# A change to a kernel

A Trainium2 kernel in Tile. Each change is traced through the code before it is run; then its result is given, and at the end why.

## The inputs

The reference program's inputs, by name, type and shape:

~~~text
L0_attn_x: float32 [4, 512, 256]
L0_attn_wq: float32 [2048, 256]
L0_attn_wk: float32 [512, 256]
L0_attn_wv: float32 [512, 256]
L0_attn_wo: float32 [256, 2048]
L0_attn_key_weights: float32 [16]
L0_ffn_router_w: float32 [256, 8]
L0_ffn_router_b: float32 [8]
L0_ffn_expert_w: float32 [8, 256, 256]
L0_ffn_expert_b: float32 [8, 256]
L0_ffn_proj_w: float32 [256, 256]
L0_ffn_proj_b: float32 [256]
L0_ffn_norm_w: float32 [256]
~~~

## The kernel

This version passes the check below.

~~~python
import math
from contextlib import ExitStack
import concourse.bass as bass
import concourse.tile as tile
from concourse import mybir
from concourse.masks import make_causal_mask, make_identity
from concourse._compat import with_exitstack
F32 = mybir.dt.float32
AF = mybir.ActivationFunctionType
ALU = mybir.AluOpType
AX = mybir.AxisListType
P = 128
B = 4
S = 512
D = 256
H = 16
KV = 4
G = H // KV
HD = 128
E = 8
NC = D // P
NT = S // P
HALF = HD // 2
BL = 32
NB = P // BL
LN_EPS = 1e-5
RMS_EPS = 1e-6
LOWEST = -3.0e38
@with_exitstack
def macaron_kernel(ctx: ExitStack, tc: tile.TileContext, x, wq, wk, wv, wo, key_weights, router_w, router_b,
                   expert_w, expert_b, proj_w, proj_b, norm_w, cos, sin, ramp, out):
    nc = tc.nc
    const = ctx.enter_context(tc.tile_pool(name="const", bufs=1))
    work = ctx.enter_context(tc.tile_pool(name="work", bufs=2))
    small = ctx.enter_context(tc.tile_pool(name="small", bufs=3))
    psum = ctx.enter_context(tc.tile_pool(name="psum", bufs=2, space=bass.MemoryType.PSUM))
    xs = [const.tile([P, NT, D], F32, tag=f"x{b}", name=f"x{b}") for b in range(B)]
    rw = const.tile([P, NC, E], F32, tag="rw", name="rw")
    rb = const.tile([P, E], F32, tag="rb", name="rb")
    rmp = const.tile([P, E], F32, tag="rmp", name="rmp")
    ew = const.tile([P, NC, E * D], F32, tag="ew", name="ew")
    eb = const.tile([P, E * D], F32, tag="eb", name="eb")
    pw = const.tile([P, NC, D], F32, tag="pw", name="pw")
    pb = const.tile([P, D], F32, tag="pb", name="pb")
    nw = const.tile([P, D], F32, tag="nw", name="nw")
    wq_sb = const.tile([P, NC, H * HD], F32, tag="wq", name="wq_sb")
    wk_sb = const.tile([P, NC, KV * HD], F32, tag="wk", name="wk_sb")
    wv_sb = const.tile([P, NC, KV * HD], F32, tag="wv", name="wv_sb")
    wo_sb = const.tile([P, H, D], F32, tag="wo", name="wo_sb")
    kws = const.tile([P, H], F32, tag="kws", name="kws")
    cos_sb = const.tile([P, S], F32, tag="cos", name="cos_sb")
    sin_sb = const.tile([P, S], F32, tag="sin", name="sin_sb")
    def load_x(b):
        nc.sync.dma_start(xs[b], x[b * S : (b + 1) * S, :].rearrange("(t p) d -> p t d", p=P))
    load_x(0)
    nc.scalar.dma_start(rw, router_w.rearrange("(c p) e -> p c e", p=P))
    nc.scalar.dma_start(rb, router_b.partition_broadcast(P))
    nc.scalar.dma_start(rmp, ramp.partition_broadcast(P))
    ew_v = ew.rearrange("p c (e f) -> p c e f", f=D)
    for j in range(4):
        for c in range(NC):
            nc.sync.dma_start(
                ew_v[:, c, 2 * j : 2 * j + 2, :],
                expert_w[2 * j : 2 * j + 2, c * P : (c + 1) * P, :].rearrange("e p f -> p e f"),
            )
    nc.scalar.dma_start(eb, expert_b.rearrange("e f -> (e f)").partition_broadcast(P))
    nc.scalar.dma_start(pw, proj_w.rearrange("(c p) f -> p c f", p=P))
    nc.scalar.dma_start(pb, proj_b.partition_broadcast(P))
    nc.scalar.dma_start(nw, norm_w.partition_broadcast(P))
    for b in range(1, B):
        load_x(b)
    nc.sync.dma_start(wk_sb, wk.rearrange("(c p) n -> p c n", p=P))
    nc.sync.dma_start(wv_sb, wv.rearrange("(c p) n -> p c n", p=P))
    nc.sync.dma_start(cos_sb, cos)
    nc.sync.dma_start(sin_sb, sin)
    nc.sync.dma_start(kws, key_weights.partition_broadcast(P))
    nc.sync.dma_start(wq_sb, wq.rearrange("(c p) n -> p c n", p=P))
    nc.sync.dma_start(wo_sb, wo)
    ident = const.tile([P, P], F32, tag="ident", name="ident")
    make_identity(nc, ident)
    mask = const.tile([P, S], F32, tag="mask", name="mask")
    nc.gpsimd.memset(mask[:, : S - P], 0.0)
    make_causal_mask(nc, mask[:, S - P :], mask_val=LOWEST)
    mhalf = const.tile([P, NT], F32, tag="mhalf", name="mhalf")
    nc.gpsimd.memset(mhalf, -0.5)
    nc.gpsimd.tensor_scalar_mul(nw, nw, 0.5)
    nc.gpsimd.tensor_scalar_mul(kws, kws, 1.0 / math.sqrt(HD))
    def layernorm(b, xn, who):
        mv = small.tile([P, NT, 2], F32, tag="mv", name=f"mv_{who}")
        rstd = small.tile([P, NT], F32, tag="rstd", name=f"rstd_{who}")
        for t in range(NT):
            st = small.tile([P, nc.vector.BN_STATS_DIM], F32, tag="st", name=f"st_{who}_{t}")
            nc.vector.bn_stats(st, xs[b][:, t, :])
            nc.vector.bn_aggr(mv[:, t, :], st)
        nc.gpsimd.tensor_scalar_add(rstd, mv[:, :, 1], LN_EPS)
        nc.gpsimd.tensor_tensor(rstd, rstd, mhalf, ALU.pow)
        for t in range(NT):
            nc.vector.tensor_scalar(
                xn[:, t, :], xs[b][:, t, :], mv[:, t, 0:1], rstd[:, t : t + 1], ALU.subtract, ALU.mult
            )
    def transposed(xn, who, tag, bufs):
        xnT = work.tile([P, NC, S], F32, tag=tag, name=f"xnT_{who}", bufs=bufs)
        for c in range(NC):
            pt = psum.tile([P, S], F32, tag="pt", name=f"ptx_{who}_{c}")
            for t in range(NT):
                nc.tensor.transpose(pt[:, t * P : (t + 1) * P], xn[:, t, c * P : (c + 1) * P], ident)
            nc.scalar.copy(xnT[:, c, :], pt)
        return xnT
    def ffn_route(f, b, within=False):
        who = f"f{f}_{b}"
        xn = work.tile([P, NT, D], F32, tag="xf", name=f"xn_{who}", bufs=1)
        layernorm(b, xn, who)
        xnT = transposed(xn, who, "xfT", 1)
        pl = psum.tile([P, NT, E], F32, tag="pj", name=f"pl_{who}")
        for t in range(NT):
            for c in range(NC):
                nc.tensor.matmul(
                    pl[:, t, :], xnT[:, c, t * P : (t + 1) * P], rw[:, c, :], start=(c == 0), stop=(c == NC - 1)
                )
        def st8(n):
            return small.tile([P, NT, E], F32, tag=n, name=f"{n}_{who}", bufs=1)
        def st1(n):
            return small.tile([P, NT], F32, tag=n, name=f"{n}_{who}", bufs=1)
        def wide(a):
            return a.unsqueeze(2).to_broadcast([P, NT, E])
        ramp_b = rmp.unsqueeze(1).to_broadcast([P, NT, E])
        def pick(values, n):
            top, last = st1(f"top{n}"), st1(f"last{n}")
            hit = st8(f"hit{n}")
            nc.vector.tensor_reduce(top, values, AX.X, ALU.max)
            nc.vector.tensor_tensor(hit, values, wide(top), ALU.is_equal)
            nc.vector.tensor_tensor(hit, hit, ramp_b, ALU.mult)
            nc.vector.tensor_reduce(last, hit, AX.X, ALU.max)
            nc.vector.tensor_tensor(hit, hit, wide(last), ALU.is_equal)
            return top, hit
        lg, rest, fw = st8("lg"), st8("rest"), st8("fw")
        nc.vector.tensor_tensor(lg, pl, rb.unsqueeze(1).to_broadcast([P, NT, E]), ALU.add)
        top1, hit1 = pick(lg, 1)
        nc.vector.scalar_tensor_tensor(rest, hit1, LOWEST, lg, ALU.mult, ALU.add)
        top2, hit2 = pick(rest, 2)
        e2, w1 = st1("e2"), st1("w1")
        nc.vector.tensor_tensor(e2, top2, top1, ALU.subtract)
        nc.scalar.activation(e2, e2, AF.Exp)
        nc.vector.tensor_scalar_add(w1, e2, 1.0)
        nc.vector.reciprocal(w1, w1)
        if within:
            nc.vector.tensor_scalar_mul(w1, w1, 0.5)
        nc.vector.tensor_tensor(e2, e2, w1, ALU.mult)
        nc.vector.tensor_tensor(hit1, hit1, wide(w1), ALU.mult)
        nc.vector.tensor_tensor(hit2, hit2, wide(e2), ALU.mult)
        nc.vector.tensor_tensor(fw, hit1, hit2, ALU.add)
        for t in range(NT):
            nc.gpsimd.tensor_tensor(xn[:, t, :], xn[:, t, :], pb, ALU.add)
        return xn, xnT, fw
    def ffn_experts(f, b, t, routed, within):
        _, xnT, fw = routed
        who = f"f{f}_{b}_{t}"
        acc = work.tile([P, D], F32, tag="acc", name=f"acc_{who}")
        for j in range(E // 2):
            ph = psum.tile(
                [P, 2 * D], F32, tag="pt" if within else "sc", name=f"ph_{who}_{j}", bufs=2 if within else 3
            )
            for c in range(NC):
                nc.tensor.matmul(
                    ph, xnT[:, c, t * P : (t + 1) * P], ew[:, c, 2 * j * D : (2 * j + 2) * D],
                    start=(c == 0), stop=(c == NC - 1),
                )
            h = work.tile([P, 2 * D], F32, tag="h", name=f"h_{who}_{j}")
            nc.vector.tensor_tensor(h, ph, eb[:, 2 * j * D : (2 * j + 2) * D], ALU.add)
            s = work.tile([P, 2 * D], F32, tag="tb", name=f"s_{who}_{j}", bufs=3)
            if within:
                nc.scalar.activation(s, h, AF.Tanh, scale=0.5)
                nc.vector.scalar_tensor_tensor(s, s, 1.0, h, ALU.add, ALU.mult)
            else:
                nc.scalar.activation(s, h, AF.Silu)
            for i in range(2):
                e = 2 * j + i
                if e == 0:
                    nc.vector.tensor_scalar_mul(acc, s[:, :D], fw[:, t, 0:1])
                else:
                    nc.vector.scalar_tensor_tensor(
                        acc, s[:, i * D : (i + 1) * D], fw[:, t, e : e + 1], acc, ALU.mult, ALU.add
                    )
        return acc
    def ffn_finish(f, b, t, routed, acc):
        xn, _, _ = routed
        who = f"f{f}_{b}_{t}"
        pt = psum.tile([P, NC, P], F32, tag="pt", name=f"ptc_{who}")
        for c in range(NC):
            nc.tensor.transpose(pt[:, c, :], acc[:, c * P : (c + 1) * P], ident)
        accT = work.tile([P, NC, P], F32, tag="accT", name=f"accT_{who}", bufs=1)
        nc.scalar.copy(accT, pt)
        po = psum.tile([P, D], F32, tag="pj", name=f"po_{who}")
        for c in range(NC):
            nc.tensor.matmul(po, accT[:, c, :], pw[:, c, :], start=(c == 0), stop=(c == NC - 1))
        y = xn[:, t, :]
        nc.vector.tensor_tensor(y, po, xn[:, t, :], ALU.add)
        sq = work.tile([P, 2 * D], F32, tag="h", name=f"sq_{who}")[:, :D]
        ms = small.tile([P, 1], F32, tag="ms", name=f"ms_{who}")
        nc.scalar.activation(sq, y, AF.Square, accum_out=ms)
        nc.gpsimd.tensor_scalar(ms, ms, 1.0 / D, RMS_EPS, ALU.mult, ALU.add)
        nc.gpsimd.tensor_tensor(ms, ms, mhalf[:, 0:1], ALU.pow)
        nc.vector.scalar_tensor_tensor(y, y, ms, nw, ALU.mult, ALU.mult)
        nc.gpsimd.tensor_tensor(xs[b][:, t, :], xs[b][:, t, :], y, ALU.add)
        if f == 1:
            r = b * S + t * P
            nc.sync.dma_start(out[r : r + P, :], xs[b][:, t, :])
    def rope(dst, ps, who, scale=None):
        tb = work.tile([P, S], F32, tag="tb", name=f"tb_{who}", bufs=3)
        lo, hi = slice(0, HALF), slice(HALF, HD)
        for o, i, table, t in ((slice(0, HD), slice(0, HD), cos_sb, dst), (lo, hi, sin_sb, tb), (hi, lo, sin_sb, tb)):
            if scale is None:
                nc.vector.tensor_tensor(t[o, :], ps[i, :], table[i, :], ALU.mult)
            else:
                nc.vector.scalar_tensor_tensor(t[o, :], ps[i, :], scale[i, :], table[i, :], ALU.mult, ALU.mult)
        nc.gpsimd.tensor_tensor(dst, dst, tb, ALU.add)
    def attn_prepare(b):
        who = f"a{b}"
        xn = work.tile([P, NT, D], F32, tag="xn", name=f"xn_{who}", bufs=1)
        layernorm(b, xn, who)
        xnT = transposed(xn, who, "xnT", 2)
        v = work.tile([P, NT, KV * HD], F32, tag="v", name=f"v_{who}")
        for t in range(NT):
            pv = psum.tile([P, KV * HD], F32, tag="pj", name=f"pv_{who}_{t}")
            for c in range(NC):
                nc.tensor.matmul(
                    pv, xnT[:, c, t * P : (t + 1) * P], wv_sb[:, c, :], start=(c == 0), stop=(c == NC - 1)
                )
            nc.scalar.copy(v[:, t, :], pv)
        return xnT, v
    def projected(xnT, w, h, who):
        ps = psum.tile([P, S], F32, tag="pj", name=f"pp_{who}")
        for c in range(NC):
            nc.tensor.matmul(
                ps, w[:, c, h * HD : (h + 1) * HD], xnT[:, c, :], start=(c == 0), stop=(c == NC - 1)
            )
        return ps
    def attn_k(b, kv, prep):
        kT = work.tile([P, S], F32, tag="kT", name=f"kT_{b}_{kv}")
        rope(kT, projected(prep[0], wk_sb, kv, f"k_{b}_{kv}"), f"k_{b}_{kv}")
        return kT
    def attn_q(b, h, prep):
        qT = work.tile([P, S], F32, tag="qT", name=f"qT_{b}_{h}", bufs=2 * G)
        rope(qT, projected(prep[0], wq_sb, h, f"q_{b}_{h}"), f"q_{b}_{h}", kws[:, h : h + 1])
        return qT
    def attn_scores(b, kv, ts, qs, kT):
        who = f"{b}_{kv}_{ts[0]}"
        run = sum(t + 1 for t in ts) * G * BL
        turned = work.tile([P, NB, NT * G * BL], F32, tag="turned", name=f"turned_{who}")
        first = 0
        for t in ts:
            n = (t + 1) * P
            nm = small.tile([P, G], F32, tag="nm", name=f"nm_{who}_{t}")
            sums = small.tile([P, G], F32, tag="sums", name=f"sums_{who}_{t}")
            place = turned[:, :, first * G * BL : (first + t + 1) * G * BL]
            prs = []
            for i in range(G):
                ps = psum.tile([P, S], F32, tag="sc", name=f"ps_{who}_{t}_{i}", bufs=3)
                nc.tensor.matmul(ps[:, :n], qs[i][:, t * P : n], kT[:, :n], start=True, stop=True)
                nc.vector.tensor_tensor_reduce(
                    out=ps[:, :n], in0=ps[:, :n], in1=mask[:, S - n :], scale=-1.0, scalar=-LOWEST,
                    op0=ALU.add, op1=ALU.min, accum_out=nm[:, i : i + 1],
                )
                pr = work.tile([P, S], F32, tag="pr", name=f"pr_{who}_{t}_{i}", bufs=5)
                nc.scalar.activation(
                    pr[:, :n], ps[:, :n], AF.Exp, bias=nm[:, i : i + 1], scale=-1.0, accum_out=sums[:, i : i + 1]
                )
                prs.append(pr)
            nc.vector.reciprocal(sums, sums)
            for i, pr in enumerate(prs):
                nc.scalar.mul(pr[:, :n], pr[:, :n], sums[:, i : i + 1])
                nc.vector.transpose(
                    place.rearrange("p c (j g q) -> p g j c q", g=G, q=BL)[:, i],
                    pr[:, :n].rearrange("p (j c k) -> p j c k", c=NB, k=BL),
                )
            first += t + 1
        prT = work.tile([P, NB, NT * G * BL], F32, tag="prT", name=f"prT_{who}")
        for a in range(NB):
            for c in range(NB):
                nc.sync.dma_start(
                    prT[c * BL : (c + 1) * BL, a, :run], turned[a * BL : (a + 1) * BL, c, :run]
                )
        return prT
    def attn_values(b, kv, ts, prT, v):
        oTs = []
        first = 0
        for t in ts:
            who = f"{b}_{kv}_{t}"
            po = psum.tile([P, G * P], F32, tag="po", name=f"pa_{who}", bufs=1)
            for j in range(t + 1):
                nc.tensor.matmul(
                    po.rearrange("p (a r) -> p a r", a=NB), v[:, j, kv * HD : (kv + 1) * HD],
                    prT[:, :, (first + j) * G * BL : (first + j + 1) * G * BL], start=(j == 0), stop=(j == t),
                )
            first += t + 1
            oT = work.tile([P, G, P], F32, tag="oT", name=f"oT_{who}")
            nc.scalar.copy(
                oT.rearrange("p g (a q) -> p g a q", a=NB), po.rearrange("p (a g q) -> p g a q", a=NB, g=G)
            )
            oTs.append((b, kv, t, oT))
        return oTs
    def attn_out(b, kv, t, oT):
        pw_ = psum.tile([P, D], F32, tag="pj", name=f"pw_{b}_{kv}_{t}")
        for i in range(G):
            nc.tensor.matmul(
                pw_, oT[:, i, :], wo_sb[:, kv * G + i, :], start=(i == 0), stop=(i == G - 1)
            )
        nc.vector.tensor_tensor(xs[b][:, t, :], pw_, xs[b][:, t, :], ALU.add)
    def ffn_steps(f, b, within):
        routed = ffn_route(f, b, within)
        yield
        late = None
        for t in range(NT):
            acc = ffn_experts(f, b, t, routed, within)
            if late is not None:
                ffn_finish(f, b, t - 1, routed, late)
            late = acc
            yield
        ffn_finish(f, b, NT - 1, routed, late)
        yield
    PARTS = ((0, 1), (2,), (3,))
    NU = KV * len(PARTS)
    groups = [(b, kv) for b in range(B) for kv in range(KV)]
    units = [(g, ts) for g in range(len(groups)) for ts in PARTS]
    prep, kTs, qTs = {}, {}, {}
    def project(g, heads):
        if g >= len(groups):
            return
        b, kv = groups[g]
        for i in heads:
            if i == 0:
                kTs[g] = attn_k(b, kv, prep[b])
            qTs[g, i] = attn_q(b, kv * G + i, prep[b])
    prTs = {}
    def score(n):
        if n < len(units):
            g, ts = units[n]
            prTs[n] = attn_scores(*groups[g], ts, [qTs[g, i] for i in range(G)], kTs[g])
    for _ in ffn_steps(0, 0, False):
        pass
    prep[0] = attn_prepare(0)
    project(0, range(G))
    score(0)
    project(1, (0,))
    score(1)
    waiting = []
    behind = []
    for n, (g, ts) in enumerate(units):
        b, kv = groups[g]
        u = n % NU
        if u == 0 and b + 1 < B:
            behind.append(ffn_steps(0, b + 1, True))
        if u == 1 and b > 0:
            behind.append(ffn_steps(1, b - 1, True))
        if u == NU // 2 + 1 and b + 1 < B:
            prep[b + 1] = attn_prepare(b + 1)
        part = PARTS.index(ts)
        project(g + (2 if part == 2 else 1), ((1, 2), (3,), (0,))[part])
        score(n + 2)
        for w in waiting:
            attn_out(*w)
        waiting = attn_values(b, kv, ts, prTs.pop(n), prep[b][1])
        while behind:
            try:
                next(behind[0])
                break
            except StopIteration:
                behind.pop(0)
    for w in waiting:
        attn_out(*w)
    for steps in behind:
        for _ in steps:
            pass
    for _ in ffn_steps(1, B - 1, False):
        pass
def kernel(**inputs):
    import numpy as np
    import concourse.bacc as bacc
    from concourse.bass_utils import run_bass_kernel_spmd
    def given(name):
        return np.asarray(inputs["L0_" + name])
    def rows(a):
        return np.ascontiguousarray(a.T)
    inv_freq = np.float32(1.0) / np.power(np.float32(10000.0), np.arange(HALF, dtype=np.float32) / np.float32(HALF))
    ang = inv_freq[:, None] * np.arange(S, dtype=np.float32)[None, :]
    cos, sin = np.cos(ang), np.sin(ang)
    arrays = {
        "x": np.ascontiguousarray(given("attn_x").reshape(B * S, D)),
        "wq": rows(given("attn_wq")),
        "wk": rows(given("attn_wk")),
        "wv": rows(given("attn_wv")),
        "wo": np.ascontiguousarray(given("attn_wo").T.reshape(H, HD, D).transpose(1, 0, 2)),
        "key_weights": given("attn_key_weights"),
        "router_w": given("ffn_router_w"),
        "router_b": given("ffn_router_b"),
        "expert_w": given("ffn_expert_w"),
        "expert_b": given("ffn_expert_b"),
        "proj_w": given("ffn_proj_w"),
        "proj_b": given("ffn_proj_b"),
        "norm_w": given("ffn_norm_w"),
        "cos": np.concatenate([cos, cos]).astype(np.float32),
        "sin": np.concatenate([sin, -sin]).astype(np.float32),
        "ramp": np.arange(E, 0, -1).astype(np.float32),
    }
    nc = bacc.Bacc("TRN2", target_bir_lowering=False, num_devices=1)
    args = [
        nc.dram_tensor(f"in_{name}_dram", a.shape, mybir.dt.from_np(a.dtype), kind="ExternalInput").ap()
        for name, a in arrays.items()
    ]
    out = nc.dram_tensor("out_0_dram", (B * S, D), F32, kind="ExternalOutput").ap()
    with tile.TileContext(nc) as tc:
        macaron_kernel(tc, *args, out)
    r = run_bass_kernel_spmd(nc, [{f"in_{name}_dram": a for name, a in arrays.items()}], core_ids=[0])
    return r.results[0]["out_0_dram"].reshape(B, S, D)
~~~

## The check

Each version is built for the chip and then run in the instruction-level simulator with its race detector on. The run must end, and the outputs must be finite and agree with the reference within bounds. A version can fail by a data race, a semaphore race, a deadlock, NaN or inf, wrong values, a read of memory that it has not written, or a refusal by the build. The simulator fills memory that was never written with NaN and refuses most reads of bytes that still belong to an earlier tile. Tile gives a tile its slot at its first write; tiles of one tag take their slots in the order in which the code first writes them, while other ready work may be reordered; a deadlock over slots is found when the kernel is built. The race detector takes semaphore waits and drains, with what follows from them, as order. Queue order serves between TensorE's matmuls and transposes, except in the row-tile case below; on another engine it does not order a compute instruction's write after an earlier compute instruction's read, whatever the distance. It also counts as data races, when nothing orders them, two engines on one PSUM bank and 32-partition quadrant, reads included; two matmuls from different row tiles of one tiling mode into one bank and quadrant; and two Pool instructions in which different Q7 cores both read or both write the same 16 partitions, the cores being counted from each operand's start partition. A wait on an engine's compute instruction covers its earlier compute instructions. Most reads of SBUF or PSUM bytes last written under another tensor's name are refused, padding included.

## Change 1, to the kernel above

~~~diff
--- before.py
+++ after.py
@@ -3,9 +3,10 @@
 import concourse.bass as bass
 import concourse.tile as tile
 from concourse import mybir
-from concourse.masks import make_causal_mask, make_identity
+from concourse.masks import make_causal_mask, make_identity, make_upper_triangular
 from concourse._compat import with_exitstack
 F32 = mybir.dt.float32
+I32 = mybir.dt.int32
 AF = mybir.ActivationFunctionType
 ALU = mybir.AluOpType
 AX = mybir.AxisListType
@@ -23,6 +24,10 @@
 HALF = HD // 2
 BL = 32
 NB = P // BL
+GB = B - 1
+NK = GB * NT
+SLOTS = 2 * NK + E - 1
+EH = E // 2
 LN_EPS = 1e-5
 RMS_EPS = 1e-6
 LOWEST = -3.0e38
@@ -34,12 +39,11 @@
     work = ctx.enter_context(tc.tile_pool(name="work", bufs=2))
     small = ctx.enter_context(tc.tile_pool(name="small", bufs=3))
     psum = ctx.enter_context(tc.tile_pool(name="psum", bufs=2, space=bass.MemoryType.PSUM))
+    dram = ctx.enter_context(tc.tile_pool(name="dram", bufs=1, space=bass.MemoryType.DRAM))
     xs = [const.tile([P, NT, D], F32, tag=f"x{b}", name=f"x{b}") for b in range(B)]
     rw = const.tile([P, NC, E], F32, tag="rw", name="rw")
     rb = const.tile([P, E], F32, tag="rb", name="rb")
     rmp = const.tile([P, E], F32, tag="rmp", name="rmp")
-    ew = const.tile([P, NC, E * D], F32, tag="ew", name="ew")
-    eb = const.tile([P, E * D], F32, tag="eb", name="eb")
     pw = const.tile([P, NC, D], F32, tag="pw", name="pw")
     pb = const.tile([P, D], F32, tag="pb", name="pb")
     nw = const.tile([P, D], F32, tag="nw", name="nw")
@@ -56,14 +60,21 @@
     nc.scalar.dma_start(rw, router_w.rearrange("(c p) e -> p c e", p=P))
     nc.scalar.dma_start(rb, router_b.partition_broadcast(P))
     nc.scalar.dma_start(rmp, ramp.partition_broadcast(P))
-    ew_v = ew.rearrange("p c (e f) -> p c e f", f=D)
-    for j in range(4):
-        for c in range(NC):
-            nc.sync.dma_start(
-                ew_v[:, c, 2 * j : 2 * j + 2, :],
-                expert_w[2 * j : 2 * j + 2, c * P : (c + 1) * P, :].rearrange("e p f -> p e f"),
-            )
-    nc.scalar.dma_start(eb, expert_b.rearrange("e f -> (e f)").partition_broadcast(P))
+    def experts(who, bias_queue):
+        ews = [work.tile([P, EH, NC, D], F32, tag="turned", name=f"ew_{who}_{i}") for i in range(2)]
+        eb = work.tile([P, E, D], F32, tag="prT", name=f"eb_{who}")
+        for j in range(4):
+            for c in range(NC):
+                e = 2 * j
+                nc.sync.dma_start(
+                    ews[e // EH][:, e % EH : e % EH + 2, c, :],
+                    expert_w[e : e + 2, c * P : (c + 1) * P, :].rearrange("e p f -> p e f"),
+                )
+        bias_queue.dma_start(
+            eb.rearrange("p e f -> p (e f)"), expert_b.rearrange("e f -> (e f)").partition_broadcast(P)
+        )
+        return ews, eb
+    dense = {0: experts(0, nc.scalar)}
     nc.scalar.dma_start(pw, proj_w.rearrange("(c p) f -> p c f", p=P))
     nc.scalar.dma_start(pb, proj_b.partition_broadcast(P))
     nc.scalar.dma_start(nw, norm_w.partition_broadcast(P))
@@ -76,6 +87,13 @@
     nc.sync.dma_start(kws, key_weights.partition_broadcast(P))
     nc.sync.dma_start(wq_sb, wq.rearrange("(c p) n -> p c n", p=P))
     nc.sync.dma_start(wo_sb, wo)
+    wb = dram.tile([E, P, NC + 1, D], F32, tag="wb", name="wb")
+    for i in range(2):
+        nc.sync.dma_start(
+            wb[i * EH : (i + 1) * EH, :, :NC, :].rearrange("e p c f -> p e (c f)"),
+            dense[0][0][i].rearrange("p e c f -> p e (c f)"),
+        )
+    nc.sync.dma_start(wb[:, :, NC, :].rearrange("e p f -> p e f"), dense[0][1])
     ident = const.tile([P, P], F32, tag="ident", name="ident")
     make_identity(nc, ident)
     mask = const.tile([P, S], F32, tag="mask", name="mask")
@@ -83,6 +101,21 @@
     make_causal_mask(nc, mask[:, S - P :], mask_val=LOWEST)
     mhalf = const.tile([P, NT], F32, tag="mhalf", name="mhalf")
     nc.gpsimd.memset(mhalf, -0.5)
+    before = const.tile([P, P], F32, tag="before", name="before")
+    make_upper_triangular(nc, before, val=1.0, diag=False)
+    ones = const.tile([P, P], F32, tag="ones", name="ones")
+    nc.gpsimd.memset(ones, 1.0)
+    tri = const.tile([P, E, E], F32, tag="tri", name="tri")
+    nc.gpsimd.memset(tri, 1.0)
+    nc.gpsimd.affine_select(
+        out=tri, in_=tri, compare_op=ALU.is_gt, fill=0.0, base=0, pattern=[[1, E], [-1, E]], channel_multiplier=0
+    )
+    count = const.tile([P, P], F32, tag="count", name="count")
+    nc.gpsimd.iota(count, pattern=[[1, P]], base=0, channel_multiplier=0, allow_small_or_imprecise_dtypes=True)
+    tens = const.tile([P, NK], F32, tag="tens", name="tens")
+    nc.gpsimd.iota(tens, pattern=[[P, NK]], base=0, channel_multiplier=0, allow_small_or_imprecise_dtypes=True)
+    token = const.tile([P, NK], F32, tag="token", name="token")
+    nc.gpsimd.iota(token, pattern=[[P, NK]], base=0, channel_multiplier=1, allow_small_or_imprecise_dtypes=True)
     nc.gpsimd.tensor_scalar_mul(nw, nw, 0.5)
     nc.gpsimd.tensor_scalar_mul(kws, kws, 1.0 / math.sqrt(HD))
     def layernorm(b, xn, who):
@@ -106,8 +139,9 @@
                 nc.tensor.transpose(pt[:, t * P : (t + 1) * P], xn[:, t, c * P : (c + 1) * P], ident)
             nc.scalar.copy(xnT[:, c, :], pt)
         return xnT
-    def ffn_route(f, b, within=False):
+    def ffn_route(f, b, group=None):
         who = f"f{f}_{b}"
+        k = NT * (b - group.first) if group else 0
         xn = work.tile([P, NT, D], F32, tag="xf", name=f"xn_{who}", bufs=1)
         layernorm(b, xn, who)
         xnT = transposed(xn, who, "xfT", 1)
@@ -126,14 +160,14 @@
         ramp_b = rmp.unsqueeze(1).to_broadcast([P, NT, E])
         def pick(values, n):
             top, last = st1(f"top{n}"), st1(f"last{n}")
-            hit = st8(f"hit{n}")
+            hit = group.hits[:, n - 1, k : k + NT, :] if group else st8(f"hit{n}")
             nc.vector.tensor_reduce(top, values, AX.X, ALU.max)
             nc.vector.tensor_tensor(hit, values, wide(top), ALU.is_equal)
             nc.vector.tensor_tensor(hit, hit, ramp_b, ALU.mult)
             nc.vector.tensor_reduce(last, hit, AX.X, ALU.max)
             nc.vector.tensor_tensor(hit, hit, wide(last), ALU.is_equal)
             return top, hit
-        lg, rest, fw = st8("lg"), st8("rest"), st8("fw")
+        lg, rest = st8("lg"), st8("rest")
         nc.vector.tensor_tensor(lg, pl, rb.unsqueeze(1).to_broadcast([P, NT, E]), ALU.add)
         top1, hit1 = pick(lg, 1)
         nc.vector.scalar_tensor_tensor(rest, hit1, LOWEST, lg, ALU.mult, ALU.add)
@@ -143,8 +177,17 @@
         nc.scalar.activation(e2, e2, AF.Exp)
         nc.vector.tensor_scalar_add(w1, e2, 1.0)
         nc.vector.reciprocal(w1, w1)
-        if within:
-            nc.vector.tensor_scalar_mul(w1, w1, 0.5)
+        if group:
+            nc.vector.tensor_scalar_mul(group.w[:, 0, k : k + NT], w1, 0.5)
+            nc.vector.tensor_tensor(group.w[:, 1, k : k + NT], e2, group.w[:, 0, k : k + NT], ALU.mult)
+            nc.vector.tensor_tensor(group.both[:, k : k + NT, :], hit1, hit2, ALU.add)
+            for i in range(k, k + NT):
+                nc.gpsimd.tensor_tensor(group.above[:, i + 1, :], group.above[:, i, :], group.both[:, i, :], ALU.add)
+            nc.sync.dma_start(
+                group.xn[k * P : (k + NT) * P, :].rearrange("(t p) d -> p t d", p=P), xn
+            )
+            return
+        fw = st8("fw")
         nc.vector.tensor_tensor(e2, e2, w1, ALU.mult)
         nc.vector.tensor_tensor(hit1, hit1, wide(w1), ALU.mult)
         nc.vector.tensor_tensor(hit2, hit2, wide(e2), ALU.mult)
@@ -152,38 +195,160 @@
         for t in range(NT):
             nc.gpsimd.tensor_tensor(xn[:, t, :], xn[:, t, :], pb, ALU.add)
         return xn, xnT, fw
-    def ffn_experts(f, b, t, routed, within):
+    def ffn_experts(f, b, t, routed, weights):
         _, xnT, fw = routed
+        ews, eb = weights
         who = f"f{f}_{b}_{t}"
-        acc = work.tile([P, D], F32, tag="acc", name=f"acc_{who}")
+        acc = work.tile([P, 2, D], F32, tag="ga", name=f"acc_{who}")[:, 0, :]
         for j in range(E // 2):
-            ph = psum.tile(
-                [P, 2 * D], F32, tag="pt" if within else "sc", name=f"ph_{who}_{j}", bufs=2 if within else 3
-            )
+            ph = psum.tile([P, 2, D], F32, tag="sc", name=f"ph_{who}_{j}", bufs=3)
+            i = 2 * j % EH
             for c in range(NC):
                 nc.tensor.matmul(
-                    ph, xnT[:, c, t * P : (t + 1) * P], ew[:, c, 2 * j * D : (2 * j + 2) * D],
+                    ph, xnT[:, c, t * P : (t + 1) * P], ews[2 * j // EH][:, i : i + 2, c, :],
                     start=(c == 0), stop=(c == NC - 1),
                 )
-            h = work.tile([P, 2 * D], F32, tag="h", name=f"h_{who}_{j}")
-            nc.vector.tensor_tensor(h, ph, eb[:, 2 * j * D : (2 * j + 2) * D], ALU.add)
-            s = work.tile([P, 2 * D], F32, tag="tb", name=f"s_{who}_{j}", bufs=3)
-            if within:
-                nc.scalar.activation(s, h, AF.Tanh, scale=0.5)
-                nc.vector.scalar_tensor_tensor(s, s, 1.0, h, ALU.add, ALU.mult)
-            else:
-                nc.scalar.activation(s, h, AF.Silu)
+            h = work.tile([P, 2, D], F32, tag="h", name=f"h_{who}_{j}")
+            nc.vector.tensor_tensor(h, ph, eb[:, 2 * j : 2 * j + 2, :], ALU.add)
+            s = work.tile([P, 2, D], F32, tag="tb", name=f"s_{who}_{j}", bufs=3)
+            nc.scalar.activation(s, h, AF.Silu)
             for i in range(2):
                 e = 2 * j + i
                 if e == 0:
-                    nc.vector.tensor_scalar_mul(acc, s[:, :D], fw[:, t, 0:1])
+                    nc.vector.tensor_scalar_mul(acc, s[:, i, :], fw[:, t, 0:1])
                 else:
-                    nc.vector.scalar_tensor_tensor(
-                        acc, s[:, i * D : (i + 1) * D], fw[:, t, e : e + 1], acc, ALU.mult, ALU.add
+                    nc.vector.scalar_tensor_tensor(acc, s[:, i, :], fw[:, t, e : e + 1], acc, ALU.mult, ALU.add)
+        return acc
+    class Group:
+        def __init__(self, f, first):
+            self.f, self.first = f, first
+            self.xn = dram.tile([NK * P, D], F32, tag=f"xn{f}", name=f"xn_dram{f}")
+            self.rows = dram.tile([SLOTS * P, D], F32, tag=f"rows{f}", name=f"rows{f}")
+            def kept(shape, n, dtype=F32):
+                return small.tile(shape, dtype, tag=n, name=f"{n}_{f}", bufs=1)
+            self.hits = kept([P, 2, NK, E], "hits")
+            self.both = kept([P, NK, E], "both")
+            self.above = kept([P, NK + 1, E], "above")
+            self.w = kept([P, 2, NK], "w")
+            self.slot = kept([P, 2, NK], "slot", I32)
+            self.source = kept([P, SLOTS], "source", I32)
+            self.expert = kept([1, SLOTS], "expert", I32)
+            nc.gpsimd.memset(self.above[:, 0, :], 0.0)
+    def ffn_slots(g):
+        f = g.f
+        def tmp(shape, n, dtype=F32):
+            return small.tile(shape, dtype, tag=n, name=f"{n}_{f}", bufs=1)
+        def wide(shape, n):
+            return work.tile(shape, F32, tag="pr", name=f"{n}_{f}", bufs=5)
+        rank = psum.tile([P, NK + 1, E], F32, tag="pj", name=f"rank_{f}")
+        nc.tensor.matmul(rank[:, :NK, :], ones, g.above[:, :NK, :], start=True, stop=False)
+        nc.tensor.matmul(rank[:, :NK, :], before, g.both, start=False, stop=True)
+        nc.tensor.matmul(rank[:, NK, :], ones, g.above[:, NK, :], start=True, stop=True)
+        more = wide([P, E, NK], "more")
+        nc.vector.tensor_tensor(
+            more, rank[:, NK, :].unsqueeze(2).to_broadcast([P, E, NK]),
+            tens.unsqueeze(1).to_broadcast([P, E, NK]), ALU.is_gt,
+        )
+        tiles, base = tmp([P, E], "tiles"), tmp([P, E], "base")
+        nc.vector.tensor_reduce(tiles, more, AX.X, ALU.add)
+        sums = wide([P, E, E], "lower")
+        nc.vector.tensor_tensor(sums, tiles.unsqueeze(1).to_broadcast([P, E, E]), tri, ALU.mult)
+        nc.vector.tensor_reduce(base, sums, AX.X, ALU.add)
+        pos = wide([P, NK, E], "pos")
+        nc.vector.scalar_tensor_tensor(
+            pos, base.unsqueeze(1).to_broadcast([P, NK, E]), float(P), rank[:, :NK, :], ALU.mult, ALU.add
+        )
+        sel = wide([P, 2, NK, E], "sel")
+        for i in range(2):
+            nc.vector.tensor_tensor(sel[:, i], g.hits[:, i], pos, ALU.mult)
+        slot = tmp([P, 2, NK], "slotf")
+        nc.vector.tensor_reduce(slot, sel, AX.X, ALU.add)
+        nc.vector.tensor_copy(g.slot, slot)
+        upto = wide([P, SLOTS, E], "upto")[0:1]
+        nc.vector.tensor_tensor(
+            upto, base[0:1, :].unsqueeze(1).to_broadcast([1, SLOTS, E]),
+            count[0:1, :SLOTS].unsqueeze(2).to_broadcast([1, SLOTS, E]), ALU.is_le,
+        )
+        number = tmp([P, SLOTS], "number")[0:1]
+        nc.vector.tensor_reduce(number, upto, AX.X, ALU.add)
+        nc.vector.tensor_scalar_add(g.expert, number, -1.0)
+        tile_i, place_i = tmp([P, 2, NK], "tilei", I32), tmp([P, 2, NK], "placei", I32)
+        nc.vector.tensor_single_scalar(tile_i, g.slot, 7, ALU.logical_shift_right)
+        nc.vector.tensor_single_scalar(place_i, g.slot, P - 1, ALU.bitwise_and)
+        tile_f, place_f = tmp([P, 2, NK], "tilef"), tmp([P, 2, NK], "placef")
+        nc.vector.tensor_copy(tile_f, tile_i)
+        nc.vector.tensor_copy(place_f, place_i)
+        source = psum.tile([P, SLOTS], F32, tag="pj", name=f"source_{f}")
+        for i in range(2):
+            inn = work.tile([P, NK, SLOTS], F32, tag="h", name=f"inn_{f}_{i}")
+            nc.vector.tensor_tensor(
+                inn, count[:, :SLOTS].unsqueeze(1).to_broadcast([P, NK, SLOTS]),
+                tile_f[:, i, :].unsqueeze(2).to_broadcast([P, NK, SLOTS]), ALU.is_equal,
+            )
+            nc.vector.tensor_tensor(inn, inn, token.unsqueeze(2).to_broadcast([P, NK, SLOTS]), ALU.mult)
+            for j in range(GB):
+                at = work.tile([P, NT, P], F32, tag="pr", name=f"at_{f}_{i}_{j}", bufs=5)
+                nc.vector.tensor_tensor(
+                    at, count.unsqueeze(1).to_broadcast([P, NT, P]),
+                    place_f[:, i, j * NT : (j + 1) * NT].unsqueeze(2).to_broadcast([P, NT, P]), ALU.is_equal,
+                )
+                for t in range(NT):
+                    k = j * NT + t
+                    nc.tensor.matmul(
+                        source, at[:, t, :], inn[:, k, :], start=(i == 0 and k == 0), stop=(i == 1 and k == NK - 1)
                     )
+        nc.vector.tensor_copy(g.source, source)
+    def ffn_slot_tiles(g, i):
+        who = f"{g.f}_{i}"
+        n = min(2, SLOTS - i)
+        wt = work.tile([P, 2, NC + 1, D], F32, tag="wt", name=f"wt_{who}")
+        xg = work.tile([P, 2, D], F32, tag="xg", name=f"xg_{who}")
+        for m in range(n):
+            e = nc.sync.value_load(g.expert[0:1, i + m : i + m + 1], min_val=0, max_val=E - 1)
+            nc.sync.dma_start(
+                wt[:, m : m + 1], wb[bass.DynSlice(e, 1)].rearrange("e p c f -> p e c f")
+            )
+            nc.gpsimd.indirect_dma_start(
+                xg[:, m, :], None, g.xn[:, :], bass.IndirectOffsetOnAxis(ap=g.source[:, i + m : i + m + 1], axis=0)
+            )
+        pt = psum.tile([P, 2, NC, P], F32, tag="pt", name=f"ptg_{who}")
+        for m in range(n):
+            for c in range(NC):
+                nc.tensor.transpose(pt[:, m, c, :], xg[:, m, c * P : (c + 1) * P], ident)
+        xT = work.tile([P, 2, NC, P], F32, tag="xT", name=f"xT_{who}", bufs=1)
+        nc.scalar.copy(xT[:, :n], pt[:, :n])
+        ph = psum.tile([P, 2, D], F32, tag="pt", name=f"phg_{who}")
+        for m in range(n):
+            for c in range(NC):
+                nc.tensor.matmul(ph[:, m, :], xT[:, m, c, :], wt[:, m, c, :], start=(c == 0), stop=(c == NC - 1))
+        h = work.tile([P, 2, D], F32, tag="h", name=f"hg_{who}")
+        nc.vector.tensor_tensor(h[:, :n], ph[:, :n], wt[:, :n, NC, :], ALU.add)
+        s = work.tile([P, 2, D], F32, tag="tb", name=f"sg_{who}", bufs=3)
+        nc.scalar.activation(s[:, :n], h[:, :n], AF.Tanh, scale=0.5)
+        nc.vector.scalar_tensor_tensor(s[:, :n], s[:, :n], 1.0, h[:, :n], ALU.add, ALU.mult)
+        nc.sync.dma_start(
+            g.rows[i * P : (i + n) * P, :].rearrange("(m p) d -> p m d", p=P), s[:, :n]
+        )
+    def ffn_residual(g, b):
+        k = NT * (b - g.first)
+        xn = work.tile([P, NT, D], F32, tag="xf", name=f"xr_{g.f}_{b}", bufs=1)
+        nc.sync.dma_start(xn, g.xn[k * P : (k + NT) * P, :].rearrange("(t p) d -> p t d", p=P))
+        for t in range(NT):
+            nc.gpsimd.tensor_tensor(xn[:, t, :], xn[:, t, :], pb, ALU.add)
+        return xn
+    def ffn_combine(g, b, t):
+        k = NT * (b - g.first) + t
+        who = f"{g.f}_{b}_{t}"
+        ga = work.tile([P, 2, D], F32, tag="ga", name=f"ga_{who}")
+        for i in range(2):
+            nc.gpsimd.indirect_dma_start(
+                ga[:, i, :], None, g.rows[:, :], bass.IndirectOffsetOnAxis(ap=g.slot[:, i, k : k + 1], axis=0)
+            )
+        acc = ga[:, 0, :]
+        nc.scalar.mul(acc, acc, g.w[:, 0, k : k + 1])
+        nc.vector.scalar_tensor_tensor(acc, ga[:, 1, :], g.w[:, 1, k : k + 1], acc, ALU.mult, ALU.add)
         return acc
-    def ffn_finish(f, b, t, routed, acc):
-        xn, _, _ = routed
+    def ffn_finish(f, b, t, xn, acc):
         who = f"f{f}_{b}_{t}"
         pt = psum.tile([P, NC, P], F32, tag="pt", name=f"ptc_{who}")
         for c in range(NC):
@@ -306,18 +471,28 @@
                 pw_, oT[:, i, :], wo_sb[:, kv * G + i, :], start=(i == 0), stop=(i == G - 1)
             )
         nc.vector.tensor_tensor(xs[b][:, t, :], pw_, xs[b][:, t, :], ALU.add)
-    def ffn_steps(f, b, within):
-        routed = ffn_route(f, b, within)
-        yield
+    def ffn_dense(f, b, weights, behind):
+        routed = ffn_route(f, b)
         late = None
         for t in range(NT):
-            acc = ffn_experts(f, b, t, routed, within)
+            acc = ffn_experts(f, b, t, routed, weights)
             if late is not None:
-                ffn_finish(f, b, t - 1, routed, late)
+                ffn_finish(f, b, t - 1, routed[0], late)
             late = acc
-            yield
-        ffn_finish(f, b, NT - 1, routed, late)
-        yield
+            behind(t)
+        ffn_finish(f, b, NT - 1, routed[0], late)
+    def ffn_finish_all(g, b):
+        xn = ffn_residual(g, b)
+        late = None
+        for t in range(NT):
+            acc = ffn_combine(g, b, t)
+            if late is not None:
+                ffn_finish(g.f, b, t - 1, xn, late)
+            late = acc
+        ffn_finish(g.f, b, NT - 1, xn, late)
+    def slot_tiles(g, first, pairs):
+        for i in range(first, first + pairs):
+            ffn_slot_tiles(g, 2 * i)
     PARTS = ((0, 1), (2,), (3,))
     NU = KV * len(PARTS)
     groups = [(b, kv) for b in range(B) for kv in range(KV)]
@@ -336,43 +511,53 @@
         if n < len(units):
             g, ts = units[n]
             prTs[n] = attn_scores(*groups[g], ts, [qTs[g, i] for i in range(G)], kTs[g])
-    for _ in ffn_steps(0, 0, False):
-        pass
+    one = Group(0, 1)
+    ffn_dense(0, 0, dense[0], lambda t: ffn_route(0, 1, one) if t == NT - 1 else None)
     prep[0] = attn_prepare(0)
     project(0, range(G))
     score(0)
     project(1, (0,))
     score(1)
+    gs = {0: one}
+    behind = {
+        0: lambda: (ffn_route(0, 2, one), ffn_route(0, 3, one)),
+        1: lambda: ffn_slots(one),
+        NU + 1: lambda: ffn_finish_all(one, 2),
+        NU + 4: lambda: ffn_finish_all(one, 3),
+        NU + 6: lambda: (gs.update({1: Group(1, 0)}), ffn_route(1, 0, gs[1])),
+        2 * NU + 6: lambda: ffn_route(1, 1, gs[1]),
+        3 * NU + 1: lambda: ffn_route(1, 2, gs[1]),
+        3 * NU + 2: lambda: ffn_slots(gs[1]),
+        3 * NU + 9: lambda: ffn_finish_all(gs[1], 0),
+        3 * NU + 10: lambda: ffn_finish_all(gs[1], 1),
+        3 * NU + 11: lambda: ffn_finish_all(gs[1], 2),
+    }
+    for f, first, shares in ((0, 2, (3, 3, 3, 3, 4)), (1, 3 * NU + 3, (3, 3, 3, 3, 4))):
+        done = 0
+        for n, share in enumerate(shares):
+            behind[first + n] = lambda f=f, done=done, share=share: slot_tiles(gs[f], done, share)
+            done += share
+    prepare_at = {NU - 5: 1, 2 * NU - 5: 2, 3 * NU - 5: 3}
     waiting = []
-    behind = []
     for n, (g, ts) in enumerate(units):
         b, kv = groups[g]
-        u = n % NU
-        if u == 0 and b + 1 < B:
-            behind.append(ffn_steps(0, b + 1, True))
-        if u == 1 and b > 0:
-            behind.append(ffn_steps(1, b - 1, True))
-        if u == NU // 2 + 1 and b + 1 < B:
-            prep[b + 1] = attn_prepare(b + 1)
+        if n in prepare_at:
+            nb = prepare_at[n]
+            if nb == 1:
+                ffn_finish_all(one, 1)
+            prep[nb] = attn_prepare(nb)
         part = PARTS.index(ts)
         project(g + (2 if part == 2 else 1), ((1, 2), (3,), (0,))[part])
         score(n + 2)
         for w in waiting:
             attn_out(*w)
         waiting = attn_values(b, kv, ts, prTs.pop(n), prep[b][1])
-        while behind:
-            try:
-                next(behind[0])
-                break
-            except StopIteration:
-                behind.pop(0)
+        if n in behind:
+            behind[n]()
+    dense[1] = experts(1, nc.sync)
     for w in waiting:
         attn_out(*w)
-    for steps in behind:
-        for _ in steps:
-            pass
-    for _ in ffn_steps(1, B - 1, False):
-        pass
+    ffn_dense(1, B - 1, dense[1], lambda t: None)
 def kernel(**inputs):
     import numpy as np
     import concourse.bacc as bacc
~~~

### Trace

1. The diff, hunk by hunk.
- Constants: GB=3, NK=12, SLOTS=31, EH=4. New DRAM pool.
- `ew` and `eb` leave const. `experts()` puts them in tags `turned` (2 slots) and `prT`.
- `wb` is a DRAM copy of weights and bias. New const tiles: `before`, `ones`, `tri`, `count`, `tens`, `token`.
- `ffn_route` gains `group`, whose branch fills hits, w, both and above and stores xn to DRAM. `xn` keeps tag `xf`, bufs=1.
- `ffn_experts` uses `sc`, `ga`, `h`, `tb`. `ffn_slots` uses `pj`, `pr`, `h`. `ffn_slot_tiles` uses `wt`, `xg`, `xT`, `pt`, `h`, `tb`. `ffn_residual` uses `xf`. `ffn_combine` uses `ga`.
- `ffn_steps` becomes `ffn_dense` with a callback. The driver runs a fixed schedule in `behind`.

2. Weights. `ews[0]` and `ews[1]` are EH·NC·D = 2048 floats, 8192 bytes, equal to `turned` (4·512 floats). `eb` is 8·256 floats, equal to `prT`. For j=0 and 1, e=0 and 2, in `ews[0]`. For j=2 and 3, e%EH=0 and 2, in `ews[1]`. All eight experts are written. In `wb`, c and f merge because the c step is 256. The third plane holds the bias. Every byte read by `wb[bass.DynSlice(e, 1)]` is written.

3. Does SBUF still fit? Per partition, rounded to 32 bytes:
- Const: x 16384, wq 16384, wo 16384, wk and wv 8192, pw, cos, sin and mask 8192, pb and nw 2048, ident 512, rw, rb, rmp, kws and mhalf 224. That is 68320. New: 512+512+256+512+64+64=1920. Sum 70240.
- Work: xf 4096, xfT 4096, h 4096, tb 6144, accT 1024, xn 4096, xnT 8192, v 16384, kT 4096, qT 16384, turned 16384, prT 16384, pr 10240, oT 4096, ga 4096, wt 12288, xg 4096, xT 2048. Sum 138240.
- Small: old tags 1408. Group: 768+384+416+96+96+128+128=2016. Slot temporaries: 672. Sum 4096.

The total is 212576. The Trainium skill's SBUF page gives 224 KiB less 16 KiB, which is 212992, and calls the result approximate. A few hundred bytes remain, so it fits on this count. The earlier version comes to 212064 by the same method.

4. Is the slot arithmetic right? `tri` keeps 1 where i−j>0, so `base[i]` sums tiles of lower experts. `more` counts k in 0..11 with total > 128k, which is the ceiling of total/128. A total is at most 1536, so 12 terms are enough. The sum of ceilings is at most 24+7=31=SLOTS. `above[k]` summed by `ones` gives earlier tiles; `before` is meant to add earlier partitions. Position = 128·base + rank. Shift by 7 and mask 127 recover tile and place. `source[place, slot]` sums token numbers; an empty place gives 0, a written row of `g.xn`. The bound 3072 assignments and token maximum 1535 are exact in fp32.

5. PSUM groups in `rank`: the first two matmuls complete columns 0..95, then `start=True` writes columns 96..103. By the Trainium skill's PSUM page `first_mm` clears bits over the bank, not data, and nothing accumulates into the first columns later. In `phg`, m=0 finishes both c before m=1 starts. `source` starts only at i=0, k=0. These are sound. Pool touches none of them.

6. Slot coverage: shares 3+3+3+3+4=16 pairs. First i=0, middle i=14, last i=30 with n=min(2,1)=1. All 31 row tiles are written before a combine at n=12-5=7, since group 0's pairs run at n=2..6. Group 1 runs at n=39..43 and combines at 45..47. The `expert` value counts `base <= slot` less one, thus 0..7.

7. Now slot lifetimes. In `ffn_dense` the calls run as follows:
- t=0: experts(0), behind(0) does nothing.
- t=1: experts(1), finish(0). t=2: experts(2), finish(1).
- t=3: experts(3), finish(2), then `behind(t)`. For the first dense call this is `ffn_route(0, 1, one) if t == NT - 1`.
- After the loop: `ffn_finish(f, b, NT - 1, routed[0], late)`.

Is `routed[0]` still live at the route? It is `xn_f0_0`, `tag="xf"`, `bufs=1`. The last finish reads `xn[:, t, :]` with t=3, writes `y = xn[:, t, :]`, and feeds y to Square, to the norm and to the residual add. The tile is therefore released only after finish(3).

8. The route creates `xn_f0_1` in the same tag with the same single slot. Its first write, the layernorm `tensor_scalar(xn[:, t, :], ...)`, has to wait for finish(3). A later instruction may be moved ahead when it is ready, so could finish(3) simply go first?

Finish(3) begins with transposes into `ptc_f0_0_3`, `tag="pt"`. The route's `transposed` writes `ptx_f0_1_0` and `ptx_f0_1_1`, also `tag="pt"`, earlier in the code. First writes within one tag keep code order, so `ptc_f0_0_3` cannot take a slot until both `ptx` tiles have been first written. Those transposes read `xn_f0_1`.

The cycle: write of `xn_f0_1` → release of `xn_f0_0` → finish(3) → slot for `ptc_f0_0_3` → first write of `ptx_f0_1_*` → write of `xn_f0_1`. The two `pt` buffers do not help, as the order is what blocks. `pj` repeats it: `pl_f0_1` precedes `po_f0_0_3`.

9. Does a similar overlap occur elsewhere? `ffn_finish_all` completes its four finishes before another `xf` tile is made, and dense call 1 has an empty callback. `xfT` of batch 0 is last read by experts(3), before the route. `ews` and `eb` of the first call end before `score(0)`. Only the callback at t=3 closes a cycle.

10. Weighing: space is tight but adds up, and index and accumulation work holds. The cycle of step 8 does not depend on data or timing and is met while the kernel is scheduled, before any simulation. The forecast is a deadlock over the `xf` slot, found by the build.

Verdict before the run: it deadlocks (chance of passing: 5 in 100).

### Result

The version deadlocked.

~~~text
DeadlockException: Deadlock detected!
Tile above_1_3777 (needed by I-3782, InstMemset from kernel.py::236) is waiting for a slot of tag 'above' of pool 'small' (bufs=1); all of that tag's slots are held by above_0_154.
Tile xn_f0_1_434 (needed by I-451, InstTensorScalarPtr from kernel.py::131) is waiting for a slot of tag 'xf' of pool 'work' (bufs=1); all of that tag's slots are held by xn_f0_0_160.
If the tiles on a line above must be live at the same time, raise bufs= for their tag or give some of them another tag.
  line 596, in kernel: with tile.TileContext(nc) as tc:
~~~

## Trying a fix

Step 8 found this fault. `xn_f0_1_434` at I-451 is the route's first layernorm write to `xf`. Its only slot is held by `xn_f0_0_160` until finish(3). The `above` line follows: `above_0_154` awaits `ffn_slots(one)`, behind the stalled route. The callback must come after the last finish.

~~~diff
--- before.py
+++ after.py
@@ -480,6 +480,6 @@
                 ffn_finish(f, b, t - 1, routed[0], late)
             late = acc
-            behind(t)
         ffn_finish(f, b, NT - 1, routed[0], late)
+        behind(NT - 1)
     def ffn_finish_all(g, b):
         xn = ffn_residual(g, b)
~~~

Finish(3) now precedes the route in code, so its `pt` and `pj` tiles are first written earlier and `xn_f0_0` can be released before `xn_f0_1` is written. The callback still runs once with t = NT - 1, and no space is added. Group 0's `above` is freed after its slots are built, long before group 1 is made. The remaining risk is a fault hidden so far: the few hundred spare bytes, the runtime weight index or the gathers. The printed arithmetic supports all three. Chance of passing: 84 in 100.

The patched version passed the check.

The run confirms that moving the callback behind the last finish cures the deadlock, and that the few hundred spare bytes, the runtime weight index and the gathers pass the check; the patched version was not run on a chip. No wait is added beyond what the single `xf` slot demands. The route loses its place ahead of the last finish. Calling it after `ffn_dense` returns would serve as well.

## Why change 1 failed

The deciding rule comes from the check's text: tiles of one tag are first written in code order. So the last finish cannot be moved ahead of the route's tiles in `pt` and `pj`, while the route waits for that finish in `xf`. The original kernel ran each batch's route and finishes as one sequence of `ffn_steps`, never a route inside another batch's.

On a chip. The build stops while the instructions are being ordered, so no program exists and nothing reaches a chip.

The trace in hindsight. The forecast was right, and steps 7 and 8 decided it. The message confirms the `xf` pair; it names no holder in `pt` or `pj`, so those links rest on the code. The space total recounts to 212576 bytes against about 208 KiB. The patched version allocates the same tiles and builds, which settles that the space fits. The trace did not foresee the `above` line, though it changes nothing: the two `Group` objects and their single slots remain in the patched version.

To carry over. When a change calls one routine inside another and both use a tag with too few slots for the tiles of both, check whether the outer one still uses its tile afterwards. Then check whether that remaining work must first write tiles of tags that the inner routine writes earlier in the code.
